# A change to a kernel

A Trainium2 kernel in raw Bass. Each change is traced through the code before it is run; then its result is given, and at the end why.

## The inputs

From the reference program:

~~~python
kernel_name = 'mk_perceiver_d2_seqx_r2_3ed189'
~~~

The reference program's inputs, by name, type and shape:

~~~text
x: float32 [8, 64, 512]
ctx_768: float32 [8, 1601, 384]
mask_BxS2_bk0: bool [8, 1601]
mask_BxS_bf1: bool [8, 64]
mask_BxS2_bf1: bool [8, 1601]
L0_xattn_ln_x_g: float32 [384]
L0_xattn_ln_x_b: float32 [384]
L0_xattn_ln_l_g: float32 [512]
L0_xattn_ln_l_b: float32 [512]
L0_xattn_qn_g: float32 [64]
L0_xattn_kn_g: float32 [64]
L0_xattn_Wq: float32 [512, 512]
L0_xattn_Wkv: float32 [1024, 384]
L0_xattn_Wlkv: float32 [1024, 512]
L0_xattn_Wo: float32 [512, 512]
L0_xattn_bo: float32 [512]
L0_attn_qkv_w: float32 [512, 1536]
L0_attn_qkv_b: float32 [1536]
L0_attn_out_w: float32 [512, 512]
L0_attn_out_b: float32 [512]
L0_ffn_Wg_s: float32 [1024, 512]
L0_ffn_Wu_s: float32 [1024, 512]
L0_ffn_Wd_s: float32 [512, 1024]
L0_ffn_Wg: float32 [8, 1024, 512]
L0_ffn_Wu: float32 [8, 1024, 512]
L0_ffn_Wd: float32 [8, 512, 1024]
L0_ffn_Wr: float32 [8, 512]
L0_ffn_rb: float32 [8]
L1_xattn_Wq: float32 [512, 128]
L1_xattn_Wk: float32 [384, 128]
L1_xattn_Wv: float32 [384, 512]
L1_xattn_W_film_in: float32 [512, 1024]
L1_xattn_b_film_in: float32 [1024]
L1_xattn_W_film_out: float32 [512, 1024]
L1_xattn_b_film_out: float32 [1024]
L1_xattn_g_norm_in: float32 [512]
L1_xattn_b_norm_in: float32 [512]
L1_xattn_g_norm_out: float32 [512]
L1_xattn_b_norm_out: float32 [512]
L1_xattn_g_ffn: float32 [512]
L1_xattn_b_ffn: float32 [512]
L1_xattn_W1: float32 [512, 2048]
L1_xattn_b1: float32 [2048]
L1_xattn_W2: float32 [2048, 512]
L1_xattn_b2: float32 [512]
L1_xattn_log_dt: float32 [512]
L1_xattn_A_re: float32 [512, 64]
L1_xattn_A_im: float32 [512, 64]
L1_xattn_C_re: float32 [512, 64]
L1_xattn_C_im: float32 [512, 64]
L1_xattn_D_skip: float32 [512]
L1_xattn_mod_gate: float32 []
L1_attn_wq: float32 [512, 512]
L1_attn_wk: float32 [512, 32]
L1_attn_wv: float32 [512, 32]
L1_attn_wo: float32 [512, 512]
L1_ffn_Wr: float32 [512, 8]
L1_ffn_W1: float32 [8, 512, 2048]
L1_ffn_W2: float32 [8, 2048, 512]
~~~

## The kernel

This version passes the check below. Parts that the changes do not touch are left out, as marked.

~~~python
from contextlib import ExitStack
import numpy as np
import concourse.bass as bass
from concourse import mybir
ALU = mybir.AluOpType
ACT = mybir.ActivationFunctionType
AXX = mybir.AxisListType.X
F32 = mybir.dt.float32
F32R = mybir.dt.float32r
BF16 = mybir.dt.bfloat16
U8 = mybir.dt.uint8
P = 128
# ... lines 13 to 16 left out
CTX, DC = 1601, 384
KC = DC // P
# ... lines 19 to 37 left out
class Core:
    def __init__(self, nc, ctx, dram, out, debug):
# ... lines 40 to 46 left out
        self.hn = ctx.enter_context(nc.sbuf_tensor("hn", [P, NT, D], F32))
def tokens(dram3):
    return dram3.rearrange("b s d -> (b s) d").rearrange("(t p) d -> p t d", p=P)
class Stage:
# ... lines 51 to 60 left out
    def sb(self, name, shape, dt=F32):
        return self.ctx.enter_context(self.nc.sbuf_tensor(f"{self.name}_{name}", shape, dt))
    def ps(self, name, shape, dt=F32):
        return self.ctx.enter_context(self.nc.psum_tensor(f"{self.name}_{name}", shape, dt))
# ... lines 65 to 76 left out
class Norm:
    def __init__(self, s, n=NT, name="norm"):
# ... lines 79 to 85 left out
    def on_vector(self, dve, src, dst, turn=0):
        n = self.n
        for t in range(n):
            dve.bn_stats(self.stats[:, t, :], src[:, t, :]).then_inc(self.own, 1)
        dve.wait_ge(self.own, n * (turn + 1))
        for t in range(n):
            dve.bn_aggr(self.mv[:, t, :], self.stats[:, t, :]).then_inc(self.measured, 1)
        dve.wait_ge(self.rooted, turn + 1)
        dve.reciprocal(self.rstd[:], self.rstd[:]).then_inc(self.inverted, 1)
        dve.wait_ge(self.inverted, turn + 1)
        for t in range(n):
            dve.tensor_scalar(dst[:, t, :], src[:, t, :], self.mv[:, t, 0:1], self.rstd[:, t:t + 1],
                              ALU.subtract, ALU.mult).then_inc(self.normed, 1)
        dve.wait_ge(self.normed, n * (turn + 1))
    def on_scalar(self, act, eps, turn=0):
        act.wait_ge(self.measured, self.n * (turn + 1))
        act.activation(self.rstd[:], self.mv[:, :, 1], ACT.Sqrt, bias=eps).then_inc(self.rooted, 1)
def scale_by_length(dve, own, out, heads, length):
# ... lines 104 to 106 left out
    return dve.scalar_tensor_tensor(out=out, in0=length.unsqueeze(2).to_broadcast([m, n, 64]), scalar=1 / 8e-8,
# ... lines 108 to 116 left out
def xattn0(g):
# ... lines 118 to 134 left out
    with Stage(nc, "a") as s:
        q_T = s.sb("q_T", [P, 4, TOK])
        kl_T = s.sb("kl_T", [P, 4, TOK])
        norm = Norm(s)
# ... lines 139 to 148 left out
        wk_centred = s.sb("wk_centred", [P, KC, D])
        k_bias = s.sb("k_bias", [P, D])
        gain = s.sb("gain", [P, KC])
        bias = s.sb("bias", [P, KC])
        swap = s.sb("swap", [P, P])
        both = s.sb("both", [P, P])
# ... lines 155 to 178 left out
        wk, mean_of = probs_T[:, 0:KC, :], probs_T[:, KC, 0:P]
# ... lines 180 to 183 left out
        wv, bo = wk_centred, k_bias
# ... lines 185 to 192 left out
        sc = [s.ps(f"sc{i}", [P, 2, D]) for i in range(2)]
        turned = [s.ps(f"turned{i}", [P, 4, P]) for i in range(2)]
        mix = s.ps("mix", [P, D])
        side = s.ps("side", [P, D])
        wk_in, small_in = s.sem("wk_in"), s.sem("small_in")
# ... lines 198 to 201 left out
        made, mask8_made = s.sem("made"), s.sem("mask8_made")
        wk_scaled, k_bias_full, k_bias_out = s.sem("wk_scaled"), s.sem("k_bias_full"), s.sem("k_bias_out")
        means_full, centred = s.sem("means_full"), s.sem("centred")
# ... lines 205 to 218 left out
        wq_in, wlk_in, wlv_in, wv_early_in = s.sem("wq_in"), s.sem("wlk_in"), s.sem("wlv_in"), s.sem("wv_early_in")
        norm_in = s.sem("norm_in")
        hT_full, hT_out, proj_full, head_squared = (s.sem("hT_full"), s.sem("hT_out"), s.sem("proj_full"),
                                                    s.sem("head_squared"))
        head_summed, head_rooted, heads_made = s.sem("head_summed"), s.sem("head_rooted"), s.sem("heads_made")
        q_full, q_out, qk_made = s.sem("q_full"), s.sem("q_out"), s.sem("qk_made")
        v_bias_full, v_bias_out, latent_v_full, latent_v_out = (s.sem("v_bias_full"), s.sem("v_bias_out"),
                                                                s.sem("latent_v_full"), s.sem("latent_v_out"))
        wv_in, wo_in, bo_in, latents_in = s.sem("wv_in"), s.sem("wo_in"), s.sem("bo_in"), s.sem("latents_in")
        mixed_in = [s.sem(f"mixed_in{i}") for i in range(PAIRS)]
        wv_scaled, x_biased = s.sem("wv_scaled"), s.sem("x_biased")
        o_even, o_full, o_out, y_full = s.sem("o_even"), s.sem("o_full"), s.sem("o_out"), s.sem("y_full")
        latents_stored = s.sem("latents_stored")
        block = s.block()
        def key_bank(b, t):
            return sc[t % 4 // 2 if b else 0][:, t % 2, :]
        def head_bank(n):
            return sc[1][:, n % 2, :]
        def turned_bank(n):
            return (mix, side)[n % 2][:].rearrange("p (k n) -> p k n", k=4)
        def mixed_place(k, h):
            return mixed_places[KC * h + k]
        def y_bank(t):
            return (flat(turned[0]), flat(turned[1]), sc[1][:, 0, :], sc[1][:, 1, :])[t]
        def probs_bank(i, q):
            n = 4 if q == 0 else 3
            return turned[i][:, 0:n, :].rearrange("p c (a q) -> p c a q", a=HALVES)
        def probs_place(h, q):
            lo, hi = (0, 4) if q == 0 else (4, 7)
            place = probs_T[:].rearrange("p (a c) n -> p c a n", a=HALVES)
            return place[:, lo:hi, :, h * SEQ:(h + 1) * SEQ]
        @block.sync
        def _(sp):
            def load_chunk(n):
                b, c = divmod(n, NCH)
                if n >= AHEAD:
                    b0, c0 = divmod(n - AHEAD, NCH)
                    sp.wait_ge(keys_full, CT * b0 + min(2 * c0 + 2, CT))
                lo, w = c * CHUNK, width(c)
                sp.dma_start(ctx_T[:, n % AHEAD, :, 0:w], d["ctx_T"][b][:, :, lo:lo + w]).then_inc(chunk_in[n % AHEAD], 16)
            def load_tokens(b):
                par = b % 2
                if b >= 2:
                    sp.wait_ge(mix_full, PAIRS * (b - 1))
                src = d["ctx"][b]
                for n, (lo, hi) in enumerate(GROUPS[:3]):
                    sp.dma_start(xn[:, par, lo:hi, :], src[lo * P:hi * P, :].rearrange("(t p) d -> p t d", p=P)
                                 ).then_inc(context_in[par][n], 16)
                sp.dma_start(xn[0:CLAST, par, CFULL, :], src[CFULL * P:CTX, :]).then_inc(context_in[par][3], 16)
                if b >= 2:
                    sp.wait_ge(mask_ready, b - 1)
                for half, (lo, hi) in enumerate(((0, WIDE), (WIDE, CTX))):
                    sp.dma_start(mask8[half * SEQ:(half + 1) * SEQ, par, 0:hi - lo],
                                 d["mask_ctx0"][b, lo:hi].partition_broadcast(SEQ)).then_inc(mask_in[par], 16)
            x = tokens(d["x"])
            for t in range(NT):
                sp.dma_start(g.x[:, t, :], x[:, t, :]).then_inc(x_in[t], 16)
            load_chunk(0)
            sp.wait_ge(mask8_made, 2)
            load_tokens(0)
            load_chunk(1)
# ... lines 280 to 286 stand in the diff
                    load_chunk(n)
                    if n == NCH - 1:
                        sp.wait_ge(proj_full, NT)
                        sp.dma_start(wv_early, d["L0_xattn_Wv"]).then_inc(wv_early_in, 16)
                if 1 <= b < NB - 1:
                    load_tokens(b + 1)
            sp.wait_ge(keys_full, NB * CT)
            sp.dma_start(wv[:], d["L0_xattn_Wv"]).then_inc(wv_in, 16)
            sp.dma_start(wo, d["L0_xattn_Wo"]).then_inc(wo_in, 16)
            sp.wait_ge(biased, NB * CT)
            sp.dma_start(bo[:], rows(d["L0_xattn_bo"])).then_inc(bo_in, 16)
            sp.wait_ge(scores_full, NB * PAIRS)
            sp.wait_ge(mix_full, (NB - 1) * PAIRS)
            for i in range(2):
                sp.wait_ge(stored[i], 16 * KC * (NB - 1) * PAIRS // 2)
            for p in range(PAIRS):
                for h in (2 * p, 2 * p + 1):
                    for k in range(KC):
                        sp.dma_start(mixed_place(k, h)[:, 0:TOK - SEQ], g.mixed_dram[:, k, h, 0:TOK - SEQ]
                                     ).then_inc(mixed_in[p], 16)
            sp.wait_ge(latents_stored, 16 * NB)
            for odd in range(2):
                sp.dma_start(latent_probs[odd * SEQ:(odd + 1) * SEQ, :, :], g.latents_dram[:, odd::2, :]
                             ).then_inc(latents_in, 16)
        @block.gpsimd
        def _(pool):
            own = Steps(pool, pool_own)
            pool.memset(mask8[:], 0).then_inc(mask8_made, 1)
            pool.wait_ge(mask8_made, 1)
            pool.memset(mask8[SEQ:P, :, 6 * P:6 * P + SEQ], 1).then_inc(mask8_made, 1)
            pool.wait_ge(mask8_made, 2)
            pool.memset(mean_of, 1.0 / DC).then_inc(made, 1)
            pool.wait_ge(made, 1)
            pool.tensor_copy(swap[:, 0:SEQ], g.ident[:, SEQ:P]).then_inc(made, 1)
            pool.wait_ge(made, 2)
            pool.tensor_copy(swap[:, SEQ:P], g.ident[:, 0:SEQ]).then_inc(made, 1)
            pool.wait_ge(made, 3)
            pool.tensor_tensor(both[:], swap[:], g.ident[:], ALU.add).then_inc(made, 1)
            pool.wait_ge(made, 4)
            own.did(pool.memset(k_T[:, :, CTX:SLOTS * P], 0.0))
            own.wait()
            for b in range(NB):
                pool.wait_ge(mask_in[b % 2], 32 * (b // 2 + 1))
                if b >= 1:
                    pool.wait_ge(latents_ready, b)
                    pool.wait_ge(scores_out, 2 * PAIRS * b)
                pool.tensor_scalar(mask[:], mask8[:, b % 2, :], MASKED, -MASKED, ALU.mult, ALU.add).then_inc(mask_ready, 1)
                pool.wait_ge(mask_ready, b + 1)
                if b >= 1:
                    pool.wait_ge(scores_full, PAIRS * b)
                else:
                    pool.wait_ge(q_out, 2 * NT)
                pool.tensor_copy(k_T[:, :, CT * P:CT * P + SEQ], kl_T[:, :, b * SEQ:(b + 1) * SEQ]
                                 ).then_inc(latents_ready, 1)
            pool.wait_ge(bo_in, 16)
            pool.tensor_tensor(g.x[:], g.x[:], bo[:].unsqueeze(1).to_broadcast([P, NT, D]), ALU.add).then_inc(x_biased, 1)
        @block.vector
        def _(dve):
            own = Steps(dve, dve_own)
            def measure(b, n):
                lo, hi = GROUPS[n]
# ... lines 348 to 364 left out
            def add_bias(b, t):
# ... lines 366 to 369 left out
                dve.scalar_tensor_tensor(out=keys[0:m, n % 4, :], in0=k_bias[0:m, :], scalar=std[0:m, t:t + 1],
                                         in1=key_bank(b, t)[0:m, :], op0=ALU.mult, op1=ALU.add).then_inc(biased, 1)
            def sum_squares(b, t):
                n, m = CT * b + t, size(t)
                dve.wait_ge(squared, n + 1)
                dve.tensor_reduce(ss[0:m, n % 4, :], sq[0:m, n % 2, :].rearrange("p (h c) -> p h c", h=8), AXX,
                                  ALU.add).then_inc(summed, 1)
            def normalise(b, t):
                n, m = CT * b + t, size(t)
                dve.wait_ge(lengths, n + 1)
                inverse = length[0:m, n % 4, :]
                heads = keys[0:m, n % 4, :].rearrange("p (h c) -> p h c", h=8)
                own.did(dve.reciprocal(inverse, inverse))
                own.wait()
                dve.scalar_tensor_tensor(out=heads, in0=inverse.unsqueeze(2).to_broadcast([m, 8, 64]),
                                         scalar=most[0:m, t:t + 1], in1=heads, op0=ALU.min,
                                         op1=ALU.mult).then_inc(keys_ready, 1)
            def take_scores(b, p):
                n = PAIRS * b + p
                if p == 0:
                    dve.wait_ge(mask_ready, b + 1)
                dve.wait_ge(scores_full, n + 1)
                for h in range(2):
                    if n >= 2:
                        dve.wait_ge(turned_probs, 4 * (n - 2) + 3 + h)
                    dve.tensor_tensor_reduce(out=probs[:, n % 2 * 2 + h, :].rearrange("p (c n) -> p c n", c=2),
                                             in0=sc[h][:, :, 0:BANK], in1=mask[:].rearrange("p (c n) -> p c n", c=2),
                                             scale=1.0, scalar=3e38, op0=ALU.add, op1=ALU.min,
                                             accum_out=top[:, n % 2, h:h + 1]).then_inc(scores_out, 1)
            def share_top(n):
                dve.wait_ge(scores_out, 2 * n + 2)
                dve.wait_ge(swapped, n + 1)
                dve.tensor_tensor(shared_top[:, n % 2, :], top[:, n % 2, :], side[:, DC:DC + 2], ALU.min
                                  ).then_inc(shared, 1)
            def put_first(b, p, q):
                n = PAIRS * b + p
                dve.wait_ge(turned_probs, 4 * n + 2 * q + 1)
                if q == 1 and p == 0 and b >= 1:
                    dve.wait_ge(latents_stored, 16 * b)
                dve.tensor_copy(probs_place(2 * p, q), probs_bank(0, q)).then_inc(first_out, 1)
            def invert(n):
                dve.wait_ge(totalled, n + 1)
                col = share[:, n % (2 * PAIRS):n % (2 * PAIRS) + 1]
                own.did(dve.reciprocal(col[0:SEQ, :], side[0:SEQ, DC + 2:DC + 3]))
                own.did(dve.reciprocal(latent_share[SEQ:P, :], side[SEQ:P, DC + 2:DC + 3]))
                own.did(dve.reciprocal(col[SEQ:P, :], side[SEQ:P, DC + 3:DC + 4]))
                own.wait()
                for h, scale in ((0, latent_share[SEQ:P, :]), (1, col[SEQ:P, :])):
                    latents = probs[SEQ:P, n % 2 * 2 + h, 6 * P:6 * P + SEQ]
                    dve.tensor_scalar(latents, latents, scale, None, ALU.mult).then_inc(latents_scaled, 1)
            def sum_heads(n):
                dve.wait_ge(head_squared, n + 1)
                dve.tensor_reduce(head_ss[:, n % 2, :], head_sq[n % 2].rearrange("p (h c) -> p h c", h=8), AXX, ALU.add
                                  ).then_inc(head_summed, 1)
            def scale_heads(n):
                dve.wait_ge(head_rooted, n + 1)
                if n >= 2:
                    dve.wait_ge(q_full, n - 1)
                scale_by_length(dve, own, heads[n % 2].rearrange("p (h c) -> p h c", h=8),
                                head_bank(n).rearrange("p (h c) -> p h c", h=8), head_length[:, n % 2, :]
                                ).then_inc(heads_made, 1)
            def put_latent_v(t):
# ... lines 432 to 450 stand in the diff
            dve.wait_ge(k_bias_out, 1)
            for b in range(NB):
                for t in range(CT):
                    if t in MEASURE_AT:
                        measure(b, MEASURE_AT[t])
                    if t in SPREAD_AT:
                        find_spread(b, SPREAD_AT[t])
                    add_bias(b, t)
                    if t >= 1:
                        sum_squares(b, t - 1)
                    if t >= 2:
                        normalise(b, t - 2)
                    if b == 0 and 0 <= t - 3 < 2 * NT:
                        scale_heads(t - 3)
                    if b == 0 and 0 <= t - 2 < 2 * NT:
                        sum_heads(t - 2)
                sum_squares(b, CT - 1)
                normalise(b, CT - 2)
                normalise(b, CT - 1)
                if b == 0:
                    for t in range(NT):
                        put_latent_v(t)
                take_scores(b, 0)
                share_top(PAIRS * b)
                for p in range(PAIRS):
                    if p + 1 < PAIRS:
                        take_scores(b, p + 1)
                        share_top(PAIRS * b + p + 1)
                    put_first(b, p, 0)
                    invert(PAIRS * b + p)
                    put_first(b, p, 1)
            dve.wait_ge(wv_in, 16)
            for k in range(KC):
                dve.tensor_scalar(wv[:, k, :], wv[:, k, :], gain[:, k:k + 1], None, ALU.mult).then_inc(wv_scaled, 1)
            dve.wait_ge(x_biased, 1)
            for t in range(NT):
                dve.wait_ge(y_full, t + 1)
                own.did(dve.tensor_tensor(g.x[:, t, :], y_bank(t), g.x[:, t, :], ALU.add))
            own.wait()
        @block.scalar
        def _(act):
            def root_group(b, n):
                lo, hi = GROUPS[n]
                m = size(hi - 1)
                act.wait_ge(measured, NG * b + n + 1)
                act.activation(std[0:m, lo:hi], mv[0:m, lo:hi, 1], ACT.Sqrt, bias=g.eps[0:m]).then_inc(rooted, 1)
            def normalise_tokens(b, t):
                m, part = size(t), xn[0:size(t), b % 2, t, :]
                act.wait_ge(spread, NG * b + t // 4 + 1)
                act.activation(part, part, ACT.Identity, scale=rstd[0:m, t:t + 1], bias=shift[0:m, t:t + 1]
                               ).then_inc(tokens_ready, 1)
            def square(b, t):
                n, m = CT * b + t, size(t)
                act.wait_ge(biased, n + 1)
                if n >= 2:
                    act.wait_ge(summed, n - 1)
                act.activation(sq[0:m, n % 2, :], keys[0:m, n % 4, :], ACT.Square).then_inc(squared, 1)
            def root(b, t):
                n, m = CT * b + t, size(t)
                act.wait_ge(summed, n + 1)
# ... lines 511 to 515 left out
            def exponential(n, h):
                act.wait_ge(shared, n + 1)
                act.activation(probs[:, n % 2 * 2 + h, :], probs[:, n % 2 * 2 + h, :], ACT.Exp, scale=-1.0,
                               bias=shared_top[:, n % 2, h:h + 1], accum_out=total[:, n % 2, h:h + 1]
# ... lines 520 to 526 left out
            def put_mix(n):
# ... lines 528 to 531 left out
                act.activation(mixed[:, n % 2, :], mix[:, 0:DC], ACT.Copy,
# ... lines 533 to 572 left out
            for part, name in ((gain, "ln_x_gT"), (bias, "ln_x_bT")):
                act.dma_start(part[:], d["L0_xattn_" + name]).then_inc(small_in, 16)
            act.dma_start(wk, d["L0_xattn_Wk"]).then_inc(wk_in, 16)
# ... lines 576 to 579 left out
            norm.on_scalar(act, g.eps[:])
            norm.on_scalar(act, g.eps[:], 1)
            act.wait_ge(norm_in, 64)
            for k in range(KD):
                act.wait_ge(hT_full, k + 1)
                act.activation(g.hT[:, k, :], (mix, side)[k % 2][:], ACT.Identity, scale=latent_gain[:, k:k + 1],
                               bias=latent_bias[:, k:k + 1]).then_inc(hT_out, 1)
# ... lines 587 to 640 left out
            def put_output_heads(p):
                act.wait_ge(o_full, p + 1)
                act.activation(o_T[:, p, :], sc[0][:, p % 2, :], ACT.Identity, bias=v_bias_T[:, p:p + 1]
# ... lines 644 to 655 left out
        def _(pe):
# ... lines 657 to 664 left out
            def project(b, t):
# ... lines 666 to 675 left out
                for k in range(KC):
                    last = pe.matmul(key_bank(b, t), ctx_T[:, n % AHEAD, k, cols], wk_centred[:, k, :], start=(k == 0),
# ... lines 678 to 690 left out
            def scores(b, p):
                if p == 0:
                    pe.wait_ge(biased, CT * (b + 1))
                    pe.wait_ge(keys_out, CT * (b + 1))
                    pe.wait_ge(latents_ready, b + 1)
                    if b == 0:
                        pe.wait_ge(q_out, 2 * NT)
                        pe.wait_ge(latent_v_out, NT)
                else:
                    pe.wait_ge(scores_out, 2 * (PAIRS * b + p))
                for c in range(2):
                    for h in range(2):
                        r = slice(h * SEQ, (h + 1) * SEQ)
                        for half in range(HALVES):
                            lo = half * WIDE + c * BANK
                            last = pe.matmul(sc[h][half * SEQ:(half + 1) * SEQ, c, 0:BANK],
                                             q_T[r, p, b * SEQ:(b + 1) * SEQ], k_T[r, p, lo:lo + BANK],
                                             start=True, stop=True)
                last.then_inc(scores_full, 1)
            def swap_tops(n):
                pe.wait_ge(scores_out, 2 * n + 2)
                side_free()
                pe.matmul(side[:, DC:DC + 2], swap[:], top[:, n % 2, :], start=True, stop=True).then_inc(swapped, 1)
                wrote["swaps"] += 1
            def add_totals(n):
                pe.wait_ge(exped, 2 * n + 2)
                side_free()
                pe.matmul(side[:, DC + 2:DC + 4], both[:], total[:, n % 2, :], start=True, stop=True
                          ).then_inc(totalled, 1)
                wrote["totals"] += 1
            def turn_probs(n, h, q):
                if q == 0:
                    pe.wait_ge(exped, 2 * n + h + 1)
                else:
                    pe.wait_ge(latents_scaled, 2 * n + h + 1)
                out = (first_out, second_out)[h]
                if 2 * n + q:
                    pe.wait_ge(out, 2 * n + q)
                lo, hi = (0, 4) if q == 0 else (4, 7)
                for c in range(lo, hi):
                    last = pe.transpose(turned[h][:, c - lo, :], probs[:, n % 2 * 2 + h, c * P:(c + 1) * P], g.ident[:])
                last.then_inc(turned_probs, 1)
            def mix_tile(n, t):
                b, p = divmod(n, PAIRS)
                m = size(t)
                if t == 0:
                    pe.wait_ge(first_out, 2 * n + 2)
                    pe.wait_ge(second_out, 2 * n + 2)
                    pe.wait_ge(tokens_ready, CT * (b + 1))
                    if n >= 1:
                        pe.wait_ge(mix_out, n)
                ins = pe.matmul(mix[:, 0:DC], probs_T[0:m, t, p * P:(p + 1) * P], xn[0:m, b % 2, t, :], start=(t == 0),
                                stop=(t == CT - 1))
                if t == CT - 1:
                    ins.then_inc(mix_full, 1)
            def turn_mix(n):
                pe.wait_ge(mix_out, n + 1)
                side_free()
                for k in range(KC):
                    last = pe.transpose(side[:, k * P:(k + 1) * P], mixed[:, n % 2, k * P:(k + 1) * P], g.ident[:])
                last.then_inc(back_full, 1)
# ... lines 752 to 766 stand in the diff
                for k in range(KD):
                    if k >= 2:
                        pe.wait_ge(hT_out, k - 1)
                    for t in range(NT):
                        last = pe.transpose((mix, side)[k % 2][:, t * P:(t + 1) * P], g.hn[:, t, k * P:(k + 1) * P],
                                            g.ident[:])
                    last.then_inc(hT_full, 1)
            def project_heads(n):
                if n == 0:
                    pe.wait_ge(hT_out, KD)
                    pe.wait_ge(wq_in, 16)
                if n == NT:
                    pe.wait_ge(wlk_in, 16)
                if n >= 2:
                    pe.wait_ge(heads_made, n - 1)
                w, t = (wq, n) if n < NT else (wlk, n - NT)
                for k in range(KD):
                    last = pe.matmul(head_bank(n), g.hT[:, k, t * P:(t + 1) * P], w[:, k, :], start=(k == 0),
                                     stop=(k == KD - 1))
                last.then_inc(proj_full, 1)
            def turn_heads(n):
                pe.wait_ge(heads_made, n + 1)
                if n >= 2:
                    pe.wait_ge(q_out, n - 1)
                for k in range(4):
                    last = pe.transpose(turned_bank(n)[:, k, :], heads[n % 2][:, k * P:(k + 1) * P], g.ident[:])
                last.then_inc(q_full, 1)
            def bias_of_values():
                pe.wait_ge(wv_early_in, 16)
                pe.wait_ge(heads_made, 2 * NT - 1)
                for k in range(KC):
                    last = pe.matmul(head_bank(0), bias[:, k:k + 1].to_broadcast([P, P]), wv_early[:, k, :],
                                     start=(k == 0), stop=(k == KC - 1))
                last.then_inc(v_bias_full, 1)
                pe.wait_ge(heads_made, 2 * NT)
                for f in range(4):
                    for k in range(KC):
                        last = pe.matmul(head_bank(1)[:, f:f + 1], wv_early[:, k, f * P:(f + 1) * P], bias[:, k:k + 1],
                                         start=(k == 0), stop=(k == KC - 1))
                last.then_inc(v_bias_full, 1)
            def latent_values(t):
                if t == 0:
                    pe.wait_ge(wlv_in, 16)
                    pe.wait_ge(v_bias_out, 2)
                if t >= 2:
                    pe.wait_ge(latent_v_out, t - 1)
                for k in range(KD):
                    last = pe.matmul(head_bank(t), g.hT[:, k, t * P:(t + 1) * P], wlv[:, k, :], start=(k == 0),
                                     stop=(k == KD - 1))
                last.then_inc(latent_v_full, 1)
            def output_heads(p):
                if p == 0:
                    pe.wait_ge(wv_scaled, KC)
                    pe.wait_ge(latents_in, 32)
                pe.wait_ge(mixed_in[p], 16 * 2 * KC)
                pe.wait_ge(back_out, PAIRS * (NB - 1) + p + 1)
                if p >= 2:
                    pe.wait_ge(o_out, p - 1)
                out = [sc[0][h * SEQ:(h + 1) * SEQ, p % 2, :] for h in range(2)]
                for k in range(KC):
                    for h in range(2):
                        at = (2 * p + h) * SEQ
                        pe.matmul(out[h], wv[:, k, at:at + SEQ], mixed_place(k, 2 * p + h), start=(k == 0), stop=False,
                                  skip_group_check=True)
# ... lines 831 to 940 left out
def causal_attention(g, name, w_dram, n_k, rope, v_dram, v_cols, wo_dram, bias_dram, scale, ahead=None):
    nc, d = g.nc, g.dram
    H, HD = 16, 32
    NQK = 4 + n_k
    NPROJ = NQK * (2 if rope else 1)
    normed = ahead is not None
    with Stage(nc, name) as s:
# ... lines 948 to 953 left out
        norm = None if normed else Norm(s)
# ... lines 955 to 970 left out
        else:
            bias = s.sb("bias", [P, NQK])
            bias_v = s.sb("bias_v", [P, v_cols])
            bias_o = s.sb("bias_o", [P, D])
        bank = s.ps("bank", [P, 4, 2, 4, SEQ])
# ... lines 976 to 983 left out
        scores_full, centred = s.sem("scores_full"), s.sem("centred")
# ... lines 985 to 995 left out
        def _(sp):
# ... lines 997 to 1001 left out
            else:
                sp.dma_start(bias[:], d[bias_dram + "_qk"]).then_inc(side_in, 16)
# ... lines 1004 to 1011 left out
        def _(pool):
# ... lines 1013 to 1019 left out
            if not rope:
                pool.wait_ge(mask_made, 2)
                pool.wait_ge(norm.normed, NT)
                pool.wait_ge(side_in, SIDE_IN)
                pool.tensor_tensor(g.x[:], g.x[:], bias_o[:].unsqueeze(1).to_broadcast([P, NT, D]),
                                   ALU.add).then_inc(biased, 1)
        @block.vector
        def _(dve):
            own = Steps(dve, dve_own)
            if not normed:
                norm.on_vector(dve, g.x, g.hn)
# ... lines 1031 to 1044 left out
            else:
                for n in range(NQK):
                    u = R_PROJ + n
                    dve.wait_ge(ring_full, u + 1)
                    own.did(dve.tensor_scalar(qk_T[:, n, :], flat(ring[u % 4]), bias[:, n:n + 1], None, ALU.add))
# ... lines 1050 to 1063 left out
            def centre(t):
# ... lines 1065 to 1068 left out
                dve.tensor_tensor(scores[:, t, :, :].rearrange("p (i c) k -> p i c k", i=4), mine,
                                  top[:, t, :].rearrange("p (i c) -> p i c", i=4).unsqueeze(3)
                                  .to_broadcast([P, 4, 4, SEQ]), ALU.subtract).then_inc(centred, 1)
            def divide(t):
# ... lines 1073 to 1077 left out
                dve.tensor_tensor(scores[:, t, :, :], scores[:, t, :, :],
                                  total[:, t, :].unsqueeze(2).to_broadcast([P, H, SEQ]),
# ... lines 1080 to 1107 left out
        def _(act):
# ... lines 1109 to 1111 left out
            if not normed:
                norm.on_scalar(act, g.eps[:])
# ... lines 1114 to 1116 left out
            def exponentiate(t):
                act.wait_ge(centred, t + 1)
# ... lines 1119 to 1142 left out
        def _(pe):
            for t in range(NT):
                if not normed:
                    pe.wait_ge(norm.normed, t + 1)
                for k in range(KD):
                    last = pe.transpose(ring[t][:, k, :], g.hn[:, t, k * P:(k + 1) * P], g.ident[:])
# ... lines 1149 to 1166 left out
            def pair_scores(pair):
                if pair >= 1:
                    pe.wait_ge(centred, 2 * pair)
                for h in range(2):
                    for b in range(2):
                        for i in range(4):
                            r = slice(HD * i, HD * i + HD)
                            pe.matmul(bank[b * SEQ:b * SEQ + SEQ, i].rearrange("p t c k -> p (t c) k"),
                                      pick_row[r, h, :], mask_row[r, h, :].unsqueeze(1).to_broadcast([HD, 8, SEQ]),
# ... lines 1176 to 1246 left out
def choose(dve, own, probs, above, equal, before, rank, chosen):
    mine = probs[:].unsqueeze(3).to_broadcast([P, NT, E_N, E_N])
    other = probs[:].unsqueeze(2).to_broadcast([P, NT, E_N, E_N])
# ... lines 1250 to 1253 left out
    own.did(dve.tensor_tensor(flat_equal, flat_equal, before[:].unsqueeze(1).to_broadcast([P, NT, E_N * E_N]),
# ... lines 1255 to 1264 left out
def shared_and_routed_experts(g):
# ... lines 1266 to 1312 left out
    with Stage(nc, "c") as s:
# ... lines 1314 to 1316 left out
        bias = s.sb("bias", [P, E_N])
        before = s.sb("before", [P, E_N * E_N])
        table = s.sb("table", [P, 2 * E_N + OVER * E_N])
        norm = Norm(s)
# ... lines 1321 to 1375 left out
        def _(sp):
            sp.dma_start(w_route[:], d["L0_ffn_Wr"]).then_inc(r_in, 16)
            sp.dma_start(bias[:], rows(d["L0_ffn_rb"])).then_inc(r_in, 16)
# ... lines 1379 to 1381 left out
            sp.dma_start(g.dispatch_dram.rearrange("(n p) d -> p n d", p=P),
                         y_rows[:, 0, :].unsqueeze(1).to_broadcast([P, ROUTED, D])).then_inc(cleared, 16)
# ... lines 1384 to 1422 left out
        def _(pool):
# ... lines 1424 to 1430 left out
            for t in range(NT):
                for k in range(TOP):
                    pool.indirect_dma_start(out=g.dispatch_dram[:, :],
                                            out_offset=bass.IndirectOffsetOnAxis(ap=slot[:, k, t:t + 1], axis=0),
                                            in_=g.hn[:, t, :], in_offset=None).then_inc(scattered, 16)
# ... lines 1436 to 1444 left out
        def _(dve):
            own = Steps(dve, dve_own)
            norm.on_vector(dve, g.x, g.hn)
# ... lines 1448 to 1451 left out
            def make_slots():
# ... lines 1453 to 1470 left out
                own.did(dve.tensor_tensor(pairs, before[:].rearrange("p (e f) -> p e f", e=E_N),
                                          over[:].unsqueeze(1).to_broadcast([P, E_N, E_N]), ALU.mult))
# ... lines 1473 to 1480 left out
                own.did(dve.scalar_tensor_tensor(out=moved, in0=place[:], scalar=P - 0.5,
                                                 in1=step[:].unsqueeze(1).to_broadcast([P, NT, E_N]), op0=ALU.is_gt,
                                                 op1=ALU.mult))
                own.did(dve.tensor_tensor(place[:], place[:], table[:, E_N:2 * E_N].unsqueeze(1)
                                          .to_broadcast([P, NT, E_N]), ALU.add))
# ... lines 1486 to 1493 left out
                own.did(dve.tensor_tensor(slot_f[:, 1, :], slot_f[:, 1, :], slot_f[:, 0, :], ALU.subtract))
# ... lines 1495 to 1497 left out
                own.did(dve.tensor_tensor(later, over_end[0:1, :].unsqueeze(1).to_broadcast([1, OVER, E_N]),
# ... lines 1499 to 1505 left out
            def make_shares():
                for k in range(TOP):
                    mine = equal[:, :, k, :]
                    own.did(dve.tensor_tensor(mine, place[:], slot_f[:, k, :].unsqueeze(2).to_broadcast([P, NT, E_N]),
# ... lines 1510 to 1519 left out
            dve.tensor_tensor(probs[:], y[0][:, 0:NT * E_N].rearrange("p (t e) -> p t e", t=NT),
                              bias[:].unsqueeze(1).to_broadcast([P, NT, E_N]), ALU.add).then_inc(biased, 1)
            choose_experts()
            for u in range(UNITS + 2):
# ... lines 1524 to 1534 left out
                if u == 3:
                    ss.on_vector(dve)
# ... lines 1537 to 1550 left out
        def _(act):
            norm.on_scalar(act, g.eps[:])
# ... lines 1553 to 1592 left out
        def _(pe):
            for t in range(NT):
                pe.wait_ge(norm.normed, t + 1)
                for k in range(KD):
                    last = pe.transpose(gate_up[t][:, k * P:(k + 1) * P], g.hn[:, t, k * P:(k + 1) * P], g.ident[:])
# ... lines 1598 to 1676 left out
def capacity_experts(g):
# ... lines 1678 to 1692 left out
    with Stage(nc, "f") as s:
# ... lines 1694 to 1696 left out
        before = s.sb("before", [P, E_N * E_N])
        slots = s.sb("slots", [P, CAP])
        bases = s.sb("bases", [P, E_N])
        earlier = s.sb("earlier", [P, NT, TOK])
        norm = Norm(s)
# ... lines 1702 to 1737 left out
        turned_full, turned_out, routed, centred = (s.sem("turned_full"), s.sem("turned_out"), s.sem("routed"),
                                                    s.sem("centred"))
# ... lines 1740 to 1754 left out
        def _(sp):
# ... lines 1756 to 1770 left out
            sp.wait_ge(norm.normed, NT)
            sp.dma_start(g.dispatch_dram[0:TOK, :].rearrange("(t p) d -> p t d", p=P), g.hn[:]).then_inc(hn_stored, 16)
# ... lines 1773 to 1818 left out
        def _(dve):
            own = Steps(dve, dve_own)
            norm.on_vector(dve, g.x, g.hn)
# ... lines 1822 to 1827 left out
            dve.tensor_tensor(probs[:], logits, stat[:].unsqueeze(2).to_broadcast([P, NT, E_N]),
                              ALU.subtract).then_inc(centred, 1)
# ... lines 1830 to 1834 left out
            own.did(dve.tensor_tensor(probs[:], probs[:], stat[:].unsqueeze(2).to_broadcast([P, NT, E_N]), ALU.mult))
# ... lines 1836 to 1880 left out
            def find_slots():
# ... lines 1882 to 1886 left out
                own.did(dve.tensor_tensor(rank8[:], mine, bases[:].unsqueeze(1).to_broadcast([P, NT, E_N]), ALU.add))
# ... lines 1888 to 1893 left out
                own.did(dve.tensor_tensor(slot_f[:, 1, :], slot_f[:, 1, :], slot_f[:, 0, :], ALU.subtract))
# ... lines 1895 to 1918 left out
        def _(act):
            act.dma_start(numbers[:], d["token_numbers"]).then_inc(r_in, 16)
            norm.on_scalar(act, g.eps[:])
# ... lines 1922 to 1925 left out
            act.wait_ge(centred, 1)
# ... lines 1927 to 1978 left out
        def _(pe):
            for t in range(NT):
                pe.wait_ge(norm.normed, t + 1)
                for k in range(KD):
                    last = pe.transpose(acc[t][:, k * P:(k + 1) * P], g.hn[:, t, k * P:(k + 1) * P], g.ident[:])
# ... lines 1984 to 1992 left out
            for e in range(E_N):
                if e >= NT:
                    pe.wait_ge(rows_out, e - NT + 1)
                for t in range(NT):
                    last = pe.transpose(acc[e % NT][:, t * P:(t + 1) * P], gate[:, t, e:e + 1].to_broadcast([P, P]),
# ... lines 1998 to 2008 left out
            def pick_rows():
                pe.wait_ge(rows_out, E_N)
                pe.wait_ge(picks_ready, NT)
                for k in range(KD):
                    j, at = divmod(k * CAP, 3 * CAP)
                    for t in range(NT):
                        last = pe.matmul(turned[j][:, at:at + CAP], g.hn[:, t, k * P:(k + 1) * P], pick[:, 0, t, :],
# ... lines 2016 to 2107 left out
class StateSpace:
# ... lines 2109 to 2139 left out
    def on_vector(self, dve):
        dve.wait_ge(self.inverse_in, 1)
        dve.reciprocal(self.v["t2"][:], self.v["t2"][:]).then_inc(self.inverse_out, 1)
    def on_gpsimd(self, pool):
# ... lines 2144 to 2153 left out
        dt = self.dt[:].unsqueeze(2).to_broadcast([P, KD, S4])
# ... lines 2155 to 2181 left out
        tt(a["ni"], a["t0"], a["t1"], ALU.subtract)
# ... lines 2183 to 2188 left out
        tt(a["rs"], a["t0"], a["t1"], ALU.subtract)
# ... lines 2190 to 2193 left out
        def grow(x, h, wr, wi, negated):
            br, bi = wr.to_broadcast([P, h, S4]), wi.to_broadcast([P, h, S4])
# ... lines 2196 to 2198 left out
            tt(yr, yr, t, ALU.add if negated else ALU.subtract)
            tt(yi, xi, br, ALU.mult)
            tt(t, xr, bi, ALU.mult)
            tt(yi, yi, t, ALU.subtract if negated else ALU.add)
        def square(c, wr, wi):
# ... lines 2204 to 2208 left out
            tt(wr, t0, t1, ALU.subtract)
# ... lines 2210 to 2213 left out
        for c in range(KD):
# ... lines 2215 to 2225 left out
            for j in range(2):
                shape = [P, half, self.STEP, 2 * S4]
                terms = tmp[:].rearrange("p (a b) n -> p a b n", a=half)
                tt(terms, coarse[:, j * half:(j + 1) * half, :, :].rearrange("p a i n -> p a (i n)").unsqueeze(2)
                   .to_broadcast(shape), fine[:].rearrange("p b i n -> p b (i n)").unsqueeze(1).to_broadcast(shape),
# ... lines 2231 to 2238 left out
def xattn1_context(g, early):
# ... lines 2240 to 2245 left out
    KEEP = 3
# ... lines 2247 to 2251 left out
    with Stage(nc, "d2") as s:
        wq = s.sb("wq", [P, KD, P])
        wk = s.sb("wk", [P, KC, P])
        norm = Norm(s)
# ... lines 2256 to 2275 left out
        mix = s.ps("mix", [P, DC])
        turned = s.ps("turned", [P, KC, SEQ])
        wk_in, wq_in = s.sem("wk_in"), s.sem("wq_in")
# ... lines 2279 to 2299 left out
        def _(sp):
            sp.dma_start(wk[:], d["L1_xattn_Wk"]).then_inc(wk_in, 16)
# ... lines 2302 to 2332 left out
        def _(pool):
# ... lines 2334 to 2338 left out
            pool.tensor_scalar(one_batch[:], stack[:, 0:NB].unsqueeze(2).to_broadcast([P, NB, P]), 1.0, 0.0, ALU.mult,
# ... lines 2340 to 2342 left out
            for b in range(NB):
                for r in range(1 if b == NB - 1 else 2):
                    pool.wait_ge(exped, 2 * b + r + 1)
                    sc = scores[:, b % KEEP, r, :]
                    pool.tensor_tensor(sc, sc, left[:, r, :], ALU.subtract).then_inc(probs_ready, 1)
        @block.vector
        def _(dve):
            own = Steps(dve, dve_own)
            norm.on_vector(dve, g.x, g.hn)
            def pick(b, r, aside=lambda: None):
                sc = scores[:, b % KEEP, r, :]
# ... lines 2354 to 2356 left out
                for n in range(ROUNDS):
                    src = sc if n == 0 else left[:, r, :]
# ... lines 2359 to 2378 left out
            sc = scores[:, b % KEEP, 1, :]
# ... lines 2380 to 2387 left out
            for j, part in enumerate((slice(0, FIRST_COLS), slice(FIRST_COLS, CTX))):
                dve.wait_ge(last_exped, 3 + 2 * j)
                dve.tensor_tensor(sc[:, part], sc[:, part], left[:, 1, part], ALU.subtract).then_inc(last_probs, 1)
        @block.scalar
        def _(act):
# ... lines 2393 to 2408 left out
            def exponentials(b, r):
# ... lines 2410 to 2415 left out
                if b == NB - 1 and r == 1:
                    act.activation(best_exp[:], best[:, b % 2, r, :], ACT.Exp, bias=top, scale=SCALE,
                                   accum_out=total[:, b % 2, r:r + 1]).then_inc(last_exped, 1)
                    for part in (slice(0, FIRST_COLS), slice(FIRST_COLS, CTX)):
                        for t in (left[:, r, part], scores[:, b % KEEP, r, part]):
                            act.activation(t, t, ACT.Exp, bias=top, scale=SCALE).then_inc(last_exped, 1)
                    return
                own.did(act.activation(best_exp[:], best[:, b % 2, r, :], ACT.Exp, bias=top, scale=SCALE,
                                       accum_out=total[:, b % 2, r:r + 1]))
                own.did(act.activation(left[:, r, :], left[:, r, :], ACT.Exp, bias=top, scale=SCALE))
                own.did(act.activation(scores[:, b % KEEP, r, :], scores[:, b % KEEP, r, :], ACT.Exp, bias=top,
# ... lines 2427 to 2444 left out
            def put_mix(b):
# ... lines 2446 to 2448 left out
                act.activation(mixed[:], mix[:], ACT.Copy).then_inc(mix_out, 1)
                act.wait_ge(turned_full, b + 1)
                act.activation(c_T[:, :, b * SEQ:(b + 1) * SEQ], turned[:], ACT.Copy).then_inc(turned_out, 1)
            norm.on_scalar(act, g.eps[:])
# ... lines 2453 to 2483 left out
        def _(pe):
            def keys(b, chunks=range(NC)):
                for c in chunks:
# ... lines 2487 to 2490 left out
                    for k in range(KC):
                        last = pe.matmul(bank_of_keys(b, c)[:, 0:hi - lo], wk[:, k, :], context_T[:, b % 2, k, lo:hi],
# ... lines 2493 to 2527 left out
            def blend(b):
# ... lines 2529 to 2531 left out
                for t in range(CT):
# ... lines 2533 to 2537 left out
                    last = pe.matmul(mix[t % 2 * SEQ:(t % 2 + 1) * SEQ, :], mean_T[0:m, t, :], context[0:m, b % 2, t, :],
# ... lines 2539 to 2546 left out
            for t in range(NT):
                pe.wait_ge(norm.normed, t + 1)
                if t >= 2:
                    pe.wait_ge(h_out, t - 1)
                for k in range(KD):
                    last = pe.transpose(mean[t % 2][:].rearrange("p (k u) n -> p k (u n)", k=KD)[:, k, :],
                                        g.hn[:, t, k * P:(k + 1) * P], g.ident[:])
                last.then_inc(h_full, 1)
            pe.wait_ge(wk_in, 16)
# ... lines 2556 to 2608 left out
def film_and_mlp(g, early, ahead):
# ... lines 2610 to 2614 left out
    with Stage(nc, "d3") as s:
# ... lines 2616 to 2635 left out
        norm = Norm(s)
# ... lines 2637 to 2673 left out
        def _(dve):
# ... lines 2675 to 2678 left out
            norm.on_vector(dve, g.hn, xin)
# ... lines 2680 to 2727 left out
            def normalize(i, t, src, dst, done=None):
# ... lines 2729 to 2731 left out
                ins = dve.tensor_scalar(dst, src, end_mv[:, i, t, 0:1], end_rstd[:, i, t:t + 1], ALU.subtract, ALU.mult)
# ... lines 2733 to 2759 left out
            each(xt, g.hn, b_film_out[:, D:2 * D], ALU.add)
            multiply(2 * NT - 2)
            multiply(2 * NT - 1)
            for t in range(NT):
                finish(t)
                measure(0, t, xt[:, t, :])
                if t:
                    normalize(0, t - 1, xt[:, t - 1, :], g.hn[:, t - 1, :], mlp_normed)
            normalize(0, NT - 1, xt[:, NT - 1, :], g.hn[:, NT - 1, :], mlp_normed)
# ... lines 2769 to 2779 left out
            for i in range(NT + 2):
# ... lines 2781 to 2784 left out
                if 0 <= i - 2 < NT:
                    normalize(2, i - 2, g.x[:, i - 2, :], g.hn[:, i - 2, :])
        @block.scalar
        def _(act):
# ... lines 2789 to 2792 left out
            norm.on_scalar(act, g.eps[:])
# ... lines 2794 to 2801 left out
            def root(n):
                i, t = ROOTS[n]
                act.wait_ge(end_measured, n + 1)
                act.activation(end_rstd[:, i, t:t + 1], end_mv[:, i, t, 1:2], ACT.Sqrt, bias=g.eps[:]).then_inc(end_rooted, 1)
            def scale(t):
                act.wait_ge(turned_full, t + 1)
                for k in range(KD):
                    last = act.activation(turned[:, k, t * P:(t + 1) * P], y[t][:, k * P:(k + 1) * P], ACT.Identity,
                                          bias=vecs["b_ffn"][:, k:k + 1], scale=vecs["g_ffn"][:, k:k + 1])
# ... lines 2811 to 2818 left out
            for m in range(FC):
                u = R_WIDE + m
                act.wait_ge(ring_full, u + 1)
                act.activation(hidden[:, m, :], ring[u % 4][:], ACT.Gelu,
                               bias=vecs["b1"][:, m:m + 1]).then_inc(wide_out, 1)
# ... lines 2824 to 2826 left out
        def _(pe):
# ... lines 2828 to 2891 left out
            for t in range(NT):
                pe.wait_ge(mlp_normed, t + 1)
                for k in range(KD):
                    last = pe.transpose(y[t][:, k * P:(k + 1) * P], g.hn[:, t, k * P:(k + 1) * P], g.ident[:])
# ... lines 2896 to 2919 left out
def state_space_alone(g):
    with Stage(g.nc, "y") as s:
# ... lines 2922 to 2931 left out
        def _(dve):
            ss.on_vector(dve)
# ... lines 2934 to 2936 left out
def constants(g):
    nc = g.nc
    with Stage(nc, "i") as s:
        cleared, made = s.sem("cleared"), s.sem("made")
        block = s.block()
        @block.gpsimd
        def _(pool):
# ... lines 2944 to 2949 left out
            pool.affine_select(out=g.ident[:], in_=g.ident[:], compare_op=ALU.not_equal, fill=1.0, base=0,
                               pattern=[[-1, P]], channel_multiplier=1).then_inc(made, 1)
            pool.wait_ge(made, 1)
# ... lines 2953 to 2983 left out
def layout(inputs):
# ... lines 2985 to 3040 left out
    wq, wk = a["L1_attn_wq"].T.reshape(D, 16, 32), a["L1_attn_wk"]
    cols = []
    for order in (even_odd, odd_even):
        cols += [wq[:, :, order].reshape(D, D)] + [wk[:, order]] * 4
# ... lines 3045 to 3069 left out
~~~

## The check

Each version is built for the chip and then run in the instruction-level simulator with its race detector on. The run must end, and the outputs must be finite and agree with the reference within bounds. A version can fail by a data race, a semaphore race, a deadlock, NaN or inf, wrong values, a read of memory that it has not written, or a refusal by the build. The simulator fills memory that was never written with NaN and refuses most reads of bytes that still belong to an earlier tile.

## Change 1, to the kernel above

~~~diff
--- before.py
+++ after.py
@@ -280,7 +280,7 @@
             load_chunk(2)
             load_chunk(3)
             load_tokens(1)
-            sp.wait_ge(centred, KC)
+            sp.wait_ge(k_bias_full, 1)
             sp.dma_start(wlv, d["L0_xattn_Wlv"]).then_inc(wlv_in, 16)
             for b in range(NB):
                 for n in range(b * NCH + AHEAD, min((b + 1) * NCH + AHEAD, NB * NCH)):
@@ -432,19 +432,20 @@
                 dve.wait_ge(latent_v_full, t + 1)
                 dve.wait_ge(v_bias_out, 1)
                 dve.tensor_tensor(latent_v[:, t, :], head_bank(t), v_bias[:], ALU.subtract).then_inc(latent_v_out, 1)
+            dve.wait_ge(wk_in, 16)
+            dve.wait_ge(small_in, 32)
+            for k in range(KC):
+                dve.tensor_scalar(wk_centred[:, k, :], wk[:, k, :], gain[:, k:k + 1], None, ALU.mult).then_inc(wk_scaled, 1)
             for t in range(NT):
                 dve.wait_ge(x_in[t], 16)
             norm.on_vector(dve, g.x, g.hn)
-            dve.wait_ge(wk_in, 16)
-            dve.wait_ge(small_in, 32)
+            dve.wait_ge(wk_scaled, KC)
+            dve.wait_ge(means_full, 1)
+            for k in range(KC):
+                dve.tensor_tensor(wk_centred[:, k, :], wk_centred[:, k, :], sc[0][:, 1, :], ALU.subtract).then_inc(centred, 1)
+            norm.on_vector(dve, g.hn, g.hn, 1)
             dve.wait_ge(k_bias_full, 1)
             dve.tensor_copy(k_bias[:], sc[0][:, 0, :]).then_inc(k_bias_out, 1)
-            for k in range(KC):
-                dve.tensor_scalar(wk[:, k, :], wk[:, k, :], gain[:, k:k + 1], None, ALU.mult).then_inc(wk_scaled, 1)
-            norm.on_vector(dve, g.hn, g.hn, 1)
-            dve.wait_ge(means_full, 1)
-            for k in range(KC):
-                dve.tensor_tensor(wk_centred[:, k, :], wk[:, k, :], sc[0][:, 1, :], ALU.subtract).then_inc(centred, 1)
             dve.wait_ge(norm_in, 64)
             dve.scalar_tensor_tensor(out=qk[:], in0=qg[:], scalar=-8.0, in1=kg[:], op0=ALU.mult, op1=ALU.mult
                                      ).then_inc(qk_made, 1)
@@ -752,15 +753,15 @@
                 wrote["backs"] += 1
             pe.wait_ge(wk_in, 16)
             pe.wait_ge(small_in, 32)
+            pe.wait_ge(made, 4)
+            pe.wait_ge(wk_scaled, KC)
+            for k in range(KC):
+                last = pe.matmul(sc[0][:, 1, :], mean_of, wk_centred[:, k, :], start=(k == 0), stop=(k == KC - 1))
+            last.then_inc(means_full, 1)
             for k in range(KC):
                 last = pe.matmul(sc[0][:, 0, :], bias[:, k:k + 1].to_broadcast([P, P]), wk[:, k, :], start=(k == 0),
                                  stop=(k == KC - 1))
             last.then_inc(k_bias_full, 1)
-            pe.wait_ge(made, 4)
-            pe.wait_ge(wk_scaled, KC)
-            for k in range(KC):
-                last = pe.matmul(sc[0][:, 1, :], mean_of, wk[:, k, :], start=(k == 0), stop=(k == KC - 1))
-            last.then_inc(means_full, 1)
             pe.wait_ge(centred, KC)
             def turn_latents():
                 pe.wait_ge(norm.normed, 2 * NT)
~~~

### Trace

1. The hunks.
 - SP: the wait ahead of the `wlv` load changes from `centred >= KC` to `k_bias_full >= 1`.
 - DVE: the gain scaling moves ahead of the norms and writes `wk_centred` instead of `wk` in place. The mean subtraction moves between the two norms and works in place on `wk_centred`. The copy `sc[0][:, 0, :]` -> `k_bias` moves from before the scaling to after the second norm.
 - PE: the means matmuls (`sc[0][:, 1, :]`, now reading `wk_centred`) go ahead of the `k_bias` matmuls (`sc[0][:, 0, :]`, reading `wk`). `pe.wait_ge(centred, KC)` stays after both.

2. SP. Where `wlv` lies is left out; suppose it covers `wk` or `mean_of` in `probs_T`. Does `k_bias_full >= 1` cover all their readers? PE passes `wk_scaled >= 3` first, so the three DVE reads of `wk` have ended. The means matmuls, which read `mean_of`, precede the `k_bias` matmuls, and the Trainium skill's TensorE page says that matmuls complete in program order. The increment sits on the last `k_bias` matmul, so every one of these reads is over.

3. Deadlock. DVE scaling needs `wk_in` 16 and `small_in` 32; ACT issues those DMAs before `norm.on_scalar`. PE then gets `wk_scaled` = 3 and `made` = 4 from the pool, and gives `means_full` = 1. DVE subtracts and brings `centred` to 3. Nothing on that path needs a later DVE step, so no cycle appears.

4. Values. DVE writes `wk_centred[:, 0..2, :]` before any read; PE waits for 3, and DVE itself waits `wk_scaled >= KC` before the in-place subtraction. `gain` multiplies `wk` as before. The `k_bias` matmuls read the raw `wk`, as they did when they ran ahead of the in-place scaling. The algebra is unchanged. Each subtraction has one PSUM input and one SBUF input and writes SBUF, which VectorE allows. The norm calls keep turns 0 and 1.

5. Banks while centring. With D = 512 (four blocks of 128), each `sc[0][:, i, :]` is 2 KiB, one bank. PE may write bank 0 (`k_bias`) while DVE reads bank 1 (means): different banks, no collision. Each group opens with `start` in its own bank.

6. The bank 0 result must survive until its copy. Who next writes `sc[0][:, 0, :]`? `key_bank(b, t)` for b = 0 is `sc[0][:, t % 2, :]`, so `project(0, 0)` writes bank 0, `project(0, 1)` bank 1, `project(0, 2)` bank 0 again.

7. What held `project(0, 0)` back before the change? DVE did `tensor_copy(k_bias[:], sc[0][:, 0, :])` ahead of the `centred` increments, so `pe.wait_ge(centred, KC)` also proved that the copy was over. Now DVE runs: 3 subtractions (`centred` = 3), the whole second norm, `wait_ge(k_bias_full, 1)`, then the copy. PE passes `centred` = 3 while the copy is still a whole norm away.

8. Could another wait on PE cover it? `turn_latents` waits `normed >= 2 * NT`, met by the second norm, which still precedes the copy. Its `hT_out` waits come from ACT, which waits `norm_in` and `hT_full`; neither follows the copy. `heads_made` is incremented in DVE's loop: `scale_heads(0)` comes at t = 3, after `add_bias(0, 0)`, which reads the output of `project(0, 0)`, so the first projection cannot depend on it. `k_bias_out` is waited on by DVE in the printed lines; no printed PE line waits for it. Lines 666 to 675, the start of `project`, are left out, as is the PE call order.

9. Bank 1 for comparison: `project(0, 1)` overwrites the means only after `centred` = 3, when all three reads have ended. That one is closed. For a later trip, `project(0, 2)` rewrites bank 0; its reuse wait is not printed.

10. Weighing. Deadlock, wrong algebra and the `wlv` overwrite are closed. What remains is DVE's read of `sc[0][:, 0, :]` against PE's `project(0, 0)` write to that bank, with no printed edge between them since the copy moved behind `centred`. A stale or overwritten `k_bias` would be a consequence, but the unordered PSUM access is met first. The reservation is a possible unseen wait in `project`. The forecast is a data race on PSUM bank 0 of `sc[0]`.

Verdict before the run: it fails with a data race (chance of passing: 17 in 100).

### Result

The version failed with a data race.

~~~text
PsumBankConflict: PSUM bank conflict (core 0): DVE READ(a_sc0) and the earlier PE WRITE(a_sc0) both use PSUM bank 0, partitions 0-31, and nothing orders them: the earlier instruction is PE instruction #9 and engine DVE is only synchronized with PE instructions through #6.
Prior Instruction I-4233 :  PE Matmult out=[dt.float32@a_sc0_set:[[1024, 128], [1, 512]]] in=[dt.float32@a_wk_centred_set+1024:[[1536, 128], [1, 512]], dt.float32@a_ctx_T_set+512:[[3072, 128], [1, 128]]] start_tensor_calc=False stop_tensor_calc=True tile_size=(128, 128) tile_position=(0, 0)  update:S[a_keys_full]++1
Current Instruction I-426 : DVE TensorCopy wait:S[a_k_bias_full]>=1 out=[dt.float32@a_k_bias_set:[[512, 128], [1, 512]]] in=[dt.float32@a_sc0_set:[[1024, 128], [1, 512]]]  update:S[a_k_bias_out]++1
~~~

## Trying a fix

Step 7 found it: DVE's `TensorCopy` I-426 reads `a_sc0` bank 0, while PE instruction #9, the first projection, writes it; DVE knows PE only through #6. PE needs a wait on `k_bias_out`; copying before the second norm keeps that wait from spanning the norm.

~~~diff
--- before.py
+++ after.py
@@ -444,7 +444,7 @@
             for k in range(KC):
                 dve.tensor_tensor(wk_centred[:, k, :], wk_centred[:, k, :], sc[0][:, 1, :], ALU.subtract).then_inc(centred, 1)
-            norm.on_vector(dve, g.hn, g.hn, 1)
             dve.wait_ge(k_bias_full, 1)
             dve.tensor_copy(k_bias[:], sc[0][:, 0, :]).then_inc(k_bias_out, 1)
+            norm.on_vector(dve, g.hn, g.hn, 1)
             dve.wait_ge(norm_in, 64)
             dve.scalar_tensor_tensor(out=qk[:], in0=qg[:], scalar=-8.0, in1=kg[:], op0=ALU.mult, op1=ALU.mult
@@ -764,4 +764,5 @@
             last.then_inc(k_bias_full, 1)
             pe.wait_ge(centred, KC)
+            pe.wait_ge(k_bias_out, 1)
             def turn_latents():
                 pe.wait_ge(norm.normed, 2 * NT)
~~~

PE cannot reach `project(0, 0)` until the copy has read bank 0. From PE the copy needs only `k_bias_full` and, for the subtractions ahead of it, `means_full`, both of which PE gives before either wait, so no cycle arises. `k_bias_out` reaches 1 once, as DVE's own wait expects. No buffer is added. The remaining risk is a second fault behind the first, likely around the left-out place of `wlv` or the left-out start of `project`; it looks small. Chance of passing: 90 in 100.

The patched version passed the check.

The patched version ran to its end. PE's wait on `k_bias_out` orders the bank 0 copy ahead of the projection, and moving the copy ahead of the second norm would not do so alone, since it still stands behind the `centred` increments; the patched version was not run on a chip. The patch cures the fault. It gives up the copy's place after the second norm, and the second norm now starts behind `k_bias_full`. Neither hunk was tested alone. Another place to mend is the copy ahead of the mean subtractions, as `centred` would then cover it.

## Why change 1 failed

The rule, from the message, is that two engines' accesses to one PSUM bank and partitions must be ordered. In the passing kernel the copy preceded the `centred` increments, so PE's wait for them covered it.

A chip could give wrong results too (not run): the projection can overwrite the bias before the copy, and the Trainium skill's PSUM page says overlapping accesses raise `PSUM_COLLISION` with wrong data.

The trace in hindsight. The forecast was right. Step 7 decided it, and step 6 supplied the colliding write. Step 8 left open the unprinted start of `project` and the PE call order; the message settles both for this case, since `project(0, 0)` ends at PE #9, directly after the six setup matmuls, and nothing orders it with the DVE copy. Step 2 rested on a supposed placement of `wlv`, and step 9 left the reuse wait of `project(0, 2)` open; the message settles neither. The patched version passed the check with both left as they were, so neither hid a fault that the check reports.

To carry over. When a PSUM access moves behind a semaphore increment in its engine's program, check whether that semaphore's waiter later accesses the same bank and partitions, and look for another wait that still orders the two.
